# A change to a kernel

A Trainium2 kernel in raw Bass. Each change is traced through the code before it is run; then its result is given, and at the end why.

## The inputs

From the reference program:

~~~python
kernel_name = 'mk_recurrent_d2_jaxref_r4_be57a7'
~~~

The reference program's inputs, by name, type and shape:

~~~text
L0_attn_x: float32 [2, 2048, 256]
L0_attn_Wq: float32 [256, 256]
L0_attn_Wk: float32 [256, 256]
L0_attn_Wv: float32 [256, 256]
L0_attn_Wo: float32 [256, 256]
L0_ffn_router_w: float32 [256, 8]
L0_ffn_w1: float32 [8, 256, 1024]
L0_ffn_w2: float32 [8, 1024, 256]
L1_attn_W_qkv: float32 [256, 3072]
L1_attn_W_out: float32 [1024, 256]
L1_ffn_Wr: float32 [8, 256]
L1_ffn_We: float32 [8, 256, 256]
~~~

## The kernel

This version passes the check below. Parts that the changes do not touch are left out, as marked.

~~~python
from contextlib import ExitStack
import concourse.bass as bass
from concourse import mybir
F32 = mybir.dt.float32
BF16 = mybir.dt.bfloat16
F32R = mybir.dt.float32r
U32 = mybir.dt.uint32
I32 = mybir.dt.int32
ALU = mybir.AluOpType
ACT = mybir.ActivationFunctionType
X = mybir.AxisListType.X
P = 128
B, S, D = 2, 2048, 256
T = B * S
NT = T // P
CH = 512
TC = CH // P
NC = T // CH
KD = D // P
E = 8
H = 16
# ... lines 22 to 27 left out
FT = F // P
# ... lines 29 to 36 left out
PARTS = ((0, 0), (0, 1), (1, 0))
DH = 64
J = H * DH
CAP1 = int(S * 2 / E * 1.5) + 1
def wait(eng, sem, value):
    if isinstance(value, int) and value <= 0:
        return
    eng.wait_ge(sem, value)
# ... lines 45 to 50 left out
class Chain:
    def __init__(self, eng, sem):
        self.eng, self.sem, self.base, self.k = eng, sem, 0, 0
    def link(self, ins):
        self.k += 1
        ins.then_inc(self.sem, 1)
        self.eng.wait_ge(self.sem, self.base + self.k)
# ... lines 58 to 60 left out
    def sb(self, name, shape, dt=F32):
        return self.ctx.enter_context(self.nc.sbuf_tensor(self.prefix + name, shape, dt))
    def ps(self, name, shape, dt=F32):
        return self.ctx.enter_context(self.nc.psum_tensor(self.prefix + name, shape, dt))
    def sem(self, name):
        return self.ctx.enter_context(self.nc.semaphore(self.prefix + name))
def build_constants(nc, keep):
    with ExitStack() as ctx:
        st = Stage(nc, ctx, "c_")
# ... lines 70 to 95 left out
    ch.link(vec.scalar_tensor_tensor(out=equal, in0=equal, scalar=-float(E), in1=keep["expert8"][:, :, :],
                                     op0=ALU.mult, op1=ALU.add))
# ... lines 98 to 126 left out
        ch.link(vec.scalar_tensor_tensor(out=half, in0=out, scalar=-0.5, in1=out, op0=ALU.mult, op1=ALU.mult))
        ch.link(vec.tensor_tensor(half, half, value, ALU.mult))
        ch.link(vec.scalar_tensor_tensor(out=out, in0=half, scalar=1.5, in1=out, op0=ALU.add, op1=ALU.mult))
# ... lines 130 to 133 left out
        ins = vec.bn_stats(stats[:, t, :], src[:, t, :])
# ... lines 135 to 137 left out
        ins = vec.bn_aggr(mv[:, t, :], stats[:, t, :])
# ... lines 139 to 143 left out
        ins = vec.tensor_scalar(dst[:, t, :], src[:, t, :], mv[:, t, 0:1], rstd[:, t:t + 1], ALU.subtract, ALU.mult)
    return ins
def stage_project(nc, io, keep, dram, early):
    with ExitStack() as ctx:
        st = Stage(nc, ctx, "p_")
# ... lines 149 to 156 left out
        half = st.sb("half", [P, 2, TC])
# ... lines 158 to 165 left out
        pst = [st.ps(f"pst{k}", [P, CH]) for k in range(KD)]
# ... lines 167 to 184 left out
        def third(eng, c, m):
            u = c % 2
            eng.wait_ge(second_part, 4 * c + m + 1)
# ... lines 188 to 190 left out
        def _(pool):
# ... lines 192 to 194 left out
            for n, (src, high, low) in enumerate(weight_sets):
                pool.wait_ge(weights_high, n + 1)
                low_part(pool, low, src, high).then_inc(weights_split, 1)
# ... lines 198 to 215 left out
        def _(sp):
            load(sp, 0)
            for n, name in enumerate(("wq", "wk")):
                sp.dma_start(wqk[:, n, :, :], io[name].rearrange("(k p) n -> p k n", p=P)).then_inc(weights_landed[0], 16)
            sp.dma_start(wvr[:, :, 0:D], io["wv"].rearrange("(k p) n -> p k n", p=P)).then_inc(weights_landed[1], 16)
            sp.dma_start(wvr[:, :, D:D + E], io["router0"].rearrange("(k p) n -> p k n", p=P)).then_inc(weights_landed[1], 16)
# ... lines 222 to 234 left out
            def fetch_early(c):
                for m in (0, 2):
                    sp.wait_ge(parts_stored[c % 2][m], 16 * (c // 2 + 1))
                at = slice(c * CH, (c + 1) * CH)
# ... lines 239 to 247 left out
            for u in range(2):
                for m in range(4):
                    sp.wait_ge(parts_stored[u][m], 16 * (NC // 2))
                sp.wait_ge(v_stored[u], 16 * (NC // 2))
            sp.wait_ge(ones_landed, 16)
        @block.vector
        def _(vec):
            vec.memset(keep["zero"][:, :], 0.0)
            ch = Chain(vec, dve_step)
            def normalise(c):
# ... lines 258 to 262 left out
                layer_norm(vec, ch, xin[:, u, :, :], xn[:, u, :, :], stats[:, u, :, :], mv[:, u, :, :], var[:, u, :],
                           half[:, u, :], rstd[:, u, :], spare[:, :], before_write).then_inc(xn_ready, 1)
# ... lines 265 to 271 left out
            def rest_of(c, m):
                wait(vec, parts_ready, 4 * (c - 1) + m + 1)
                vec.wait_ge(first_part, 4 * c + m + 1)
                vec.scalar_tensor_tensor(out=rest[:, m, :], in0=psq[m][:, :], scalar=HD ** -0.5 if m < 2 else 1.0,
                                         in1=parts[:, c % 2, m, 0, :], op0=ALU.mult, op1=ALU.subtract).then_inc(rest_ready, 1)
# ... lines 277 to 289 left out
        def _(act):
            def high_turned(c):
# ... lines 292 to 295 left out
                act.copy(xnt[u][0][:, 1, :], pst[1][:, :]).then_inc(high_ready, 1)
# ... lines 297 to 301 left out
            def second(c, m):
                act.wait_ge(rest_ready, 4 * c + m + 1)
                act.copy(parts[:, c % 2, m, 1, :], rest[:, m, :]).then_inc(second_part, 1)
# ... lines 305 to 313 left out
            for n, (src, high, low) in enumerate(weight_sets):
                act.wait_ge(weights_landed[n], 32)
                act.copy(high, src).then_inc(weights_high, 1)
# ... lines 317 to 372 left out
def attention_plan():
# ... lines 374 to 396 left out
    def wanted(done):
        at = done / total
# ... lines 399 to 438 left out
RING = 3
# ... lines 440 to 455 left out
        st = Stage(nc, ctx, "g_")
# ... lines 457 to 461 left out
def stage_attention(nc, io, keep, dram, early):
# ... lines 463 to 469 left out
    with ExitStack() as ctx:
        st = Stage(nc, ctx, "a_")
# ... lines 472 to 481 left out
        sums = st.sb("sums", [P, CH])
# ... lines 483 to 492 left out
        pss = [st.ps(f"pss{k}", [P, 2, CH]) for k in range(2)]
# ... lines 494 to 498 left out
        s_ready, exp_done, pv_done = st.sem("s_ready"), st.sem("exp_done"), st.sem("pv_done")
# ... lines 500 to 509 left out
        def _(pool):
# ... lines 511 to 521 left out
            for k in range(n):
                pool.dma_start(table[:, k * CH:(k + 1) * CH], keep["zero"][:, :]).then_inc(cleared, 16)
# ... lines 524 to 548 left out
        def _(sp):
# ... lines 550 to 558 left out
            for s, r in plan:
                if s[0] == "S" and s[1] > begun:
                    begun = s[1]
                    if begun + 1 < GROUPS:
                        wait(sp, pv_done, begun * n_pv)
# ... lines 564 to 570 left out
        def _(pe):
            def a_step(s, r):
# ... lines 573 to 575 left out
                u, bank = g % 2, ring[r % RING]
# ... lines 577 to 585 left out
            for s, r in plan:
# ... lines 587 to 623 left out
                elif s[0] == "PV":
# ... lines 625 to 639 left out
                    ins.then_inc(pv_done, 1)
# ... lines 641 to 651 left out
        def _(act):
# ... lines 653 to 660 left out
            for s, r in plan:
# ... lines 662 to 666 left out
                elif s[0] == "S" and s[4] % 2 == 1:
# ... lines 668 to 670 left out
                    wait(act, pv_done, idx // 2 - 1)
                    act.activation(probs[:, idx % 4, :, lo:CH], pss[idx % 2][:, :, lo:CH], ACT.Exp).then_inc(exp_done, 1)
# ... lines 673 to 675 left out
                elif s[0] == "COPY":
                    act.wait_ge(pv_done, pv)
                    if last_o is not None:
                        act.wait_ge(ring_full, last_o + 1)
                    act.copy(sums[:, :], acc[:, :]).then_inc(sums_copied, 1)
# ... lines 681 to 685 left out
        def _(vec):
# ... lines 687 to 689 left out
            den, kept, chosen, clipped, slot = (small[:, k, :] for k in range(5))
# ... lines 691 to 693 left out
            def route(n, r):
# ... lines 695 to 705 left out
                elif n == 5:
                    vec.tensor_copy(onehot16[:, :, :], onehot).then_inc(onehot_ready, 1)
                    vec.tensor_tensor(shifted, L, spread(top[:, :]), ALU.subtract).then_inc(shifted_ready, 1)
# ... lines 709 to 743 left out
                elif n == 20:
                    vec.tensor_scalar(keep["slot_put"][:, :], clipped, SKIP, None, ALU.add).then_inc(slots_ready, 1)
            counts_taken = next(r for s, r in plan if s == ("RT", ROUTE_COUNT)) + 1
            ch.link(vec.memset(neg_parts[:, :, :], 0.0))
            for s, r in plan:
                bank = ring[r % RING]
# ... lines 750 to 764 left out
                elif s[0] == "MT":
# ... lines 766 to 768 left out
                    vec.tensor_copy(neg_rows[:, c % 2, :], bank[0:3 * GH * TC, 0:P // 2].bitcast(BF16)).then_inc(ring_taken, 1)
# ... lines 770 to 780 left out
def stage_experts(nc, io, keep, dram):
    ST = CAP0 // P
    PIECES = 2 * KD
    with ExitStack() as ctx:
        st = Stage(nc, ctx, "e_")
# ... lines 786 to 794 left out
        pst = [st.ps(f"pst{k}", [P, CAP0]) for k in range(KD)]
# ... lines 796 to 802 left out
        y_ready, y_taken, stored = st.sem("y_ready"), st.sem("y_taken"), st.sem("stored")
# ... lines 804 to 812 left out
        def weight_piece(u, m):
            if m < KD:
                return w1[u][:, m, :], w1_r[u][0][:, m, :], w1_r[u][1][:, m, :]
            some = slice((m - KD) * FT // KD, (m - KD + 1) * FT // KD)
            return w2[u][:, some, :], w2_r[u][0][:, some, :], w2_r[u][1][:, some, :]
        def low_piece(eng, e, u, m, ready):
            src, high, low = weight_piece(u, m)
            eng.wait_ge(w_high, PIECES * e + m + 1)
            eng.tensor_tensor(low, src, high.bitcast(F32), ALU.subtract).then_inc(ready, 1)
# ... lines 822 to 835 left out
        def _(pool):
            for e, u, i, last in experts(pool):
# ... lines 838 to 841 left out
                pool.dma_start(dram["expert_out"][bass.ds(e * CAP0, CAP0), :].rearrange("(t p) d -> p t d", p=P),
                               yout[:, :, :]).then_inc(stored, 16)
            pool.wait_ge(stored, 16 * E)
        @block.tensor
        def _(pe):
# ... lines 847 to 855 left out
            for e, u, i, last in experts(pe):
# ... lines 857 to 870 left out
                for t in range(ST):
# ... lines 872 to 879 left out
                    ins.then_inc(y_ready, 1)
        @block.scalar
        def _(act):
            def high_piece(u, m):
                src, high, _ = weight_piece(u, m)
                act.copy(high, src).then_inc(w_high, 1)
            def high_rows(e, u):
# ... lines 887 to 889 left out
                act.copy(rows_r[u][0][:, 1, :], pst[1][:, :]).then_inc(turn_high, 1)
# ... lines 891 to 893 left out
            for e, u, i, last in experts(act):
                for f in range(FT):
# ... lines 896 to 898 left out
                    if f == 0:
                        wait(act, y_ready, ST * (e - 1))
                    act.wait_ge(gelu_ready, FT * e + f + 1)
                    act.copy(hidden[u][0][:, f, :], gelu[:, f % 4, :]).then_inc(h_high, 1)
                    if f in (3, 6) and not last:
                        if f == 3:
                            act.wait_ge(landed[1 - u], 48 * (i + 1 + u))
                            wait(act, y_ready, ST * e)
# ... lines 907 to 912 left out
        def _(vec):
# ... lines 914 to 922 left out
            for e, u, i, last in experts(vec):
                for f in range(FT):
                    vec.wait_ge(h_high, FT * e + f + 1)
                    vec.tensor_tensor(hidden[u][1][:, f, :], gelu[:, f % 4, :], hidden[u][0][:, f, :].bitcast(F32),
                                      ALU.subtract).then_inc(hidden_ready, 1)
                if not last:
                    low_rows(e + 1, 1 - u)
                for t in range(ST):
                    vec.wait_ge(y_ready, ST * e + t + 1)
                    if t == 0:
                        wait(vec, stored, 16 * e)
                    vec.tensor_copy(yout[:, t, :], psy[t % 2][:, :]).then_inc(y_taken, 1)
def stage_join(nc, io, keep, dram):
    with ExitStack() as ctx:
        st = Stage(nc, ctx, "j_")
# ... lines 938 to 942 left out
        ot = st.sb("ot", [P, 2, KD, CH])
        silu = st.sb("silu", [P, 2, TC, D])
        x1 = st.sb("x1", [P, 2, TC, D])
# ... lines 946 to 950 left out
        half = st.sb("half", [P, 2, TC])
# ... lines 952 to 958 left out
        pst = [st.ps(f"pst{k}", [P, CH]) for k in range(KD)]
        psx = [st.ps(f"psx{k}", [P, CH]) for k in range(KD)]
        pss = [st.ps(f"pss{k}", [P, 2, D]) for k in range(2)]
# ... lines 962 to 964 left out
        piece = st.sb("piece", [P, EARLY, J])
        pieces = []
        for k in range(KD):
            for n in range(3):
                at = slice(n * J, (n + 1) * J)
                pieces.append((io["w_qkv"][k * P:(k + 1) * P, at], *(keep["wqkv"][r][:, k, at] for r in range(2))))
            for n in range(E * D // J):
# ... lines 972 to 980 stand in the diff
        o_turned, ot_ready, s_ready, silu_ready = (st.sem("o_turned"), st.sem("ot_ready"), st.sem("s_ready"),
                                                   st.sem("silu_ready"))
        s_taken = st.sem("s_taken")
# ... lines 984 to 996 left out
        def _(sp):
            sp.dma_start(wo[:, :, :], io["wo"].rearrange("(k p) n -> p k n", p=P)).then_inc(weights_landed, 16)
            sp.dma_start(wr[:, :, :], io["router1"].rearrange("(k p) n -> p k n", p=P)).then_inc(weights_landed, 16)
# ... lines 1000 to 1002 left out
            def store(c, u):
                sp.wait_ge(x1_ready, c + 1)
                sp.dma_start(tiles(dram["x1"], c), x1[:, u, :, :]).then_inc(x1_stored[u], 16)
            load(0, 0)
            load(1, 1)
            def load_piece(m):
                into = piece[:, m % EARLY, :]
                if len(pieces[m][0].shape) == 3:
                    into = into.rearrange("p (e d) -> p e d", d=D)
                if m >= EARLY:
                    sp.wait_ge(piece_ready, m - EARLY + 1)
# ... lines 1014 to 1020 stand in the diff
                    load(2 * i + u + 2, u)
            for m in range(EARLY, len(pieces)):
                load_piece(m)
            store(NC - 2, 0)
            store(NC - 1, 1)
# ... lines 1026 to 1032 stand in the diff
                pool.wait_ge(piece_high, m + 1)
                low_part(pool, pieces[m][2], piece[:, m % EARLY, :], pieces[m][1]).then_inc(piece_ready, 1)
            for c in range(NC):
                u = c % 2
# ... lines 1037 to 1039 left out
                for t in range(TC):
                    n = c * TC + t
                    pool.indirect_dma_start(yin[:, u, t, :], None, dram["expert_out"],
                                            bass.IndirectOffsetOnAxis(ap=keep["slot_get"][:, n:n + 1], axis=0)
# ... lines 1044 to 1049 left out
        def _(pe):
# ... lines 1051 to 1059 left out
            def front(c, n, u):
                pe.wait_ge(in_landed[u], 32 * (n + 1))
                wait(pe, ot_ready, c)
# ... lines 1063 to 1069 left out
                pe.wait_ge(ot_ready, c + 1)
# ... lines 1071 to 1092 left out
        def _(act):
            def high_piece(m):
                act.wait_ge(piece_landed[m % EARLY], 16 * (m // EARLY + 1))
                act.copy(pieces[m][1], piece[:, m % EARLY, :]).then_inc(piece_high, 1)
            def take_logits(c):
                act.wait_ge(l_ready, c + 1)
                act.copy(logits[:, :, bass.ds(c * TC, TC)].rearrange("p e t -> p t e"), psl[:, :, :]).then_inc(l_taken, 1)
            def front(c, n, u):
# ... lines 1101 to 1103 left out
                act.copy(ot[:, u, 1, :], pst[1][:, :]).then_inc(ot_ready, 1)
# ... lines 1105 to 1112 left out
            def back(c, n, u):
# ... lines 1114 to 1116 left out
                act.copy(xnt[:, u, 1, :], psx[1][:, :]).then_inc(xnt_ready, 1)
# ... lines 1118 to 1129 left out
        def _(vec):
            ch = Chain(vec, dve_step)
            def front(c, n, u):
# ... lines 1133 to 1142 left out
                vec.tensor_tensor(x1[:, u, :, :], xin[:, u, :, :], silu[:, u, :, :], ALU.add).then_inc(x1_ready, 1)
                vec.wait_ge(x1_ready, c + 1)
                layer_norm(vec, ch, x1[:, u, :, :], xn[:, u, :, :], stats[:, u, :, :], mv[:, u, :, :], var[:, u, :],
                           half[:, u, :], rstd[:, u, :], spare[:, :], lambda: wait(vec, x_turned, ago(c))
# ... lines 1147 to 1149 left out
            vec.wait_ge(l_taken, NC)
# ... lines 1151 to 1155 left out
            ch.link(vec.tensor_tensor(b["both"], b["onehot0"], b["onehot1"], ALU.add))
            vec.tensor_copy(both16[:, :, :], b["both"]).then_inc(onehot_ready, 1)
            vec.tensor_tensor(s["gap"], s["top1"], s["top0"], ALU.subtract).then_inc(gap_ready, 1)
# ... lines 1159 to 1167 left out
            ch.link(vec.tensor_tensor(b["both"], b["onehot0"], b["onehot1"], ALU.add))
            ch.link(vec.tensor_tensor(keep["coef"][:, :, :].rearrange("p t e -> p e t"), b["both"], b["fits"], ALU.mult))
PAIRS = H // 2
# ... lines 1171 to 1188 left out
class Banks:
# ... lines 1190 to 1192 left out
        self.at = {use: n for n, use in enumerate(uses)}
    def bank(self, t, s):
        return self.at[t, s] % self.banks
# ... lines 1196 to 1198 left out
    def filled(self, t, s, kinds):
        return sum(use[1][0] in kinds for use in self.uses[:self.at[t, s] + 1])
    def emptied(self, t, s):
        return sum(EMPTIER[use[1][0]] == EMPTIER[s[0]] for use in self.uses[:self.at[t, s] + 1])
def stage_windows(nc, io, keep, dram, out):
    steps = window_steps()
    ending_steps = [s for s in steps if s[0] != "X"]
    last_steps = [s for s in ending_steps if s[0] not in ("W", "QR", "KR") and s[0] != "R"]
    orders = [steps] * (NT - 2) + [ending_steps, last_steps]
    work = Banks(2, [(-1, ("W", n)) for n in range(6)] +
                 [(t, s) for t in range(NT) for s in orders[t] if s[0] in ("W", "E", "OUT")])
    turns = Banks(3, [(-1, ("R", n)) for n in range(4)] + [(t, s) for t in range(NT) for s in orders[t] if s[0] in ("T", "R")])
    BEFORE_WORK, WORK = 6, 10
    BEFORE_TURNS, TURNS = 4, 12
    with ExitStack() as ctx:
        st = Stage(nc, ctx, "w_")
        wqkv, we, wout = keep["wqkv"], keep["we"], keep["wout"]
        rope = st.sb("rope", [P, 2, 3, DH // 2])
        masks = st.sb("masks", [P, 4, P])
        xnt = st.sb("xnt", [P, 2, KD, P])
        xr = [st.sb(f"xr{r}", [P, 2, KD, P], F32R) for r in range(2)]
        x1 = st.sb("x1", [P, 2, D])
        raw = st.sb("raw", [P, 2, J])
        rot = st.sb("rot", [P, 2, J])
        crossed = st.sb("crossed", [P, 2, J])
# ... lines 1224 to 1239 stand in the diff
        pso = st.ps("pso", [P, 4, P])
        pool_set = st.sem("pool_set")
        x_high, x_ready, turn_high = st.sem("x_high"), st.sem("x_ready"), st.sem("turn_high")
        rope_landed = [st.sem(f"rope_landed{u}") for u in range(2)]
        xt_landed = [st.sem(f"xt_landed{u}") for u in range(2)]
        x1_landed = [st.sem(f"x1_landed{u}") for u in range(2)]
        work_ready, s_ready, t_ready = st.sem("work_ready"), st.sem("s_ready"), st.sem("t_ready")
        work_taken = {w: st.sem("work_taken_" + w) for w in ("act", "dve")}
# ... lines 1248 to 1254 stand in the diff
        dve_step, pool_step = st.sem("dve_step"), st.sem("pool_step")
        keys_cleared = st.sem("keys_cleared")
        block = ctx.enter_context(nc.Block())
        out_rows = out.rearrange("b s d -> (b s) d")
        def tiles(eng):
# ... lines 1260 to 1264 left out
        def heads(ap):
            return ap.rearrange("p (h s x) -> p h s x", s=2, x=DH // 2)
        wide = [P, H, DH // 2]
        def rotary(eng, r, n, table):
            src = raw[:, r, :]
            cos, sin, minus_sin = (rope[:, table, k, :] for k in range(3))
            if n < 2:
                return eng.tensor_tensor(heads(crossed[:, r, :])[:, :, n, :], heads(src)[:, :, 1 - n, :],
                                         (minus_sin, sin)[n].unsqueeze(1).to_broadcast(wide), ALU.mult)
            half = slice((n % 2) * J // 2, (n % 2 + 1) * J // 2)
            if n < 4:
                return eng.tensor_tensor(rot[:, r, half].rearrange("p (h x) -> p h x", x=DH // 2),
                                         src[:, half].rearrange("p (h x) -> p h x", x=DH // 2),
                                         cos.unsqueeze(1).to_broadcast([P, H, DH // 2]), ALU.mult)
            return eng.tensor_tensor(rot[:, r, half], rot[:, r, half], crossed[:, r, half], ALU.add)
        @block.sync
        def _(sp):
            def load_x(at, u):
                sp.dma_start(xnt[:, u, :, :], dram["xnt1"][:, :, bass.ds(at, P)].rearrange("k p n -> p k n")
                             ).then_inc(xt_landed[u], 16)
            def load_rope(at, u):
                sp.dma_start(rope[:, u, :, :], io["rope"][bass.ds(at, P), :, :]).then_inc(rope_landed[u], 16)
# ... lines 1287 to 1289 left out
            for t, u, i, order in tiles(sp):
                at = snap(sp, t * P)
                if not (isinstance(t, int) and t >= NT - 2):
                    ahead = snap(sp, (t + 2) * P)
                    sp.wait_ge(x_ready, t + 1)
                    load_x(ahead, u)
                    sp.wait_ge(q_rotated, 2 * (t + 1))
# ... lines 1297 to 1303 stand in the diff
        def _(pool):
            ch = Chain(pool, pool_step)
            def low_rows(tile, u):
                pool.wait_ge(x_high, tile + 1)
                pool.tensor_tensor(xr[1][:, u, :, :], xnt[:, u, :, :], xr[0][:, u, :, :].bitcast(F32), ALU.subtract
                                   ).then_inc(x_ready, 1)
            def rotate(n, t, taken, table, landed):
                if n == 0:
                    pool.wait_ge(rope_landed[table], landed)
                    wait(pool, work_taken["act"], taken)
                    wait(pool, t_ready, BEFORE_TURNS + TURNS * t)
                    wait(pool, k_rotated, 2 * (t + 1))
                ins = rotary(pool, 1, n, table)
                if n < 4:
                    ch.link(ins)
                else:
                    ins.then_inc(k_rotated, 1)
# ... lines 1321 to 1334 left out
            for t, u, i, order in tiles(pool):
                ch.base, ch.k = start + t * 4, 0
                for s in order:
                    if s[0] == "N":
                        p = s[1]
                        wait(pool, inv_ready, PAIRS * t + p + 1)
# ... lines 1341 to 1343 left out
                        rotate(s[1], t, 6 * (t + 1) + 4, 1 - u, 16 * (i + 1 + u))
                    elif s[0] == "X":
                        low_rows(t + 2, u)
# ... lines 1347 to 1353 stand in the diff
                before = work.before(t, s)
                if before is not None:
                    who = EMPTIER[before[1][0]]
                    pe.wait_ge(gated if who == "gate" else work_taken[who], work.emptied(*before))
                return work.bank(t, s)
            def turn_bank(t, s):
                before = turns.before(t, s)
                if before is not None:
                    pe.wait_ge(turn_taken[EMPTIER[before[1][0]]], turns.emptied(*before))
                return turns.bank(t, s)
            def widths(bank, src, moving):
                pairs = [(k, a, b) for k in range(KD) for a, b in PARTS]
                for m, (k, a, b) in enumerate(pairs):
                    ins = pe.matmul(psw[bank][:, :], xr[a][:, src, k, :], moving(b, k),
                                    start=(m == 0), stop=(m == len(pairs) - 1))
                return ins
            def project(n, bank, src):
                widths(bank, src, lambda r, k: wqkv[r][:, k, n * CH:(n + 1) * CH]).then_inc(work_ready, 1)
            def turn(n, bank, tile):
                pe.wait_ge((q_rotated, k_rotated)[n % 2], 2 * tile + n // 2 + 1)
                for j in range(4):
                    pair = 4 * (n // 2) + j
                    ins = pe.transpose(pst[bank][:, j, :], rot[:, n % 2, pair * P:(pair + 1) * P], keep["identity"][:, :])
                ins.then_inc(t_ready, 1)
            pe.wait_ge(x_ready, 1)
            for n in range(6):
                project(n, work_bank(-1, ("W", n)), 0)
            for n in range(4):
                turn(n, turn_bank(-1, ("R", n)), 0)
            pe.wait_ge(pool_set, 1)
            for t, u, i, order in tiles(pe):
                for s in order:
                    if s[0] == "S":
                        p = s[1]
                        if p % 4 == 0:
                            pe.wait_ge(turn_taken["dve"], 4 * t + 2 * (p // 4) + 2)
# ... lines 1390 to 1396 stand in the diff
                        if s[1] == 0:
                            pe.wait_ge(x_ready, t + 2)
                        project(s[1], bank, 1 - u)
                    elif s[0] == "E":
                        widths(work_bank(t, s), u, lambda r, k: we[r][:, k, 2 * s[1]:2 * s[1] + 2, :]).then_inc(work_ready, 1)
                    elif s[0] == "T":
                        p = s[1]
                        wait(pe, p_ready, PAIRS * t + p + 1)
                        bank = turn_bank(t, s)
                        for e in range(2):
                            for slot in range(2):
                                ins = pe.transpose(pst[bank][:, 2 * e + slot, :], probs[:, p % 4, e, slot * P:(slot + 1) * P],
                                                   keep["identity"][:, :])
                        ins.then_inc(t_ready, 1)
                    elif s[0] == "R":
                        turn(s[1], turn_bank(t, s), t + 1)
                    elif s[0] == "PV":
                        p = s[1]
                        pe.wait_ge(turn_taken["act"], turns.emptied(t, ("T", p)))
                        if p == 0:
                            pe.wait_ge(work_taken["act"], 6 * (t + 1))
                            wait(pe, ot_ready, 2 * t)
                        if p == 4:
                            wait(pe, ot_ready, 2 * t + 1)
                        for slot in range(2):
                            values = v[(t if slot == u else t - 1) % 3]
                            for e in range(2):
                                h = 2 * p + e
                                ins = pe.matmul(pso[e * DH:(e + 1) * DH, p % 4, :], values[:, h * DH:(h + 1) * DH],
                                                pt[:, p % 2, 2 * e + slot, :], start=(slot == 0), stop=(slot == 1))
                        ins.then_inc(pv_done, 1)
                    elif s[0] == "OUT":
                        bank = work_bank(t, s)
# ... lines 1430 to 1436 stand in the diff
            def take_work(n, t):
                act.wait_ge(work_ready, work.filled(t, ("W", n), ("W", "E")))
                half = slice((n % 2) * CH, (n % 2 + 1) * CH)
                if n < 4:
                    wait(act, (q_rotated, k_rotated)[n // 2], 2 * (t + 1))
                    into = raw[:, n // 2, half]
                else:
                    wait(act, pv_done, PAIRS * t)
                    into = v[(t + 1) % 3][:, half]
                act.activation(into, psw[work.bank(t, ("W", n))][:, :], ACT.Copy, scale=-DH ** -0.5 if n < 2 else 1.0
                               ).then_inc(work_taken["act"], 1)
            def high_turned(n, tile):
                bank = turns.bank(tile - 1, ("R", n))
                act.wait_ge(t_ready, turns.filled(tile - 1, ("R", n), ("T", "R")))
                wait(act, s_ready, PAIRS * tile if n >= 2 else PAIRS * (tile - 1) + PAIRS // 2)
                four = slice(4 * (n // 2), 4 * (n // 2) + 4)
                for e in range(2):
                    head = slice(e * DH, (e + 1) * DH)
                    into = ks[head, four, e, tile % 2, :] if n % 2 else qs[head, four, e, :]
                    ins = act.copy(into, pst[bank][head, :, :])
                ins.then_inc(turn_high, 1)
            def high_rows(tile, u, landed):
                act.wait_ge(xt_landed[u], landed)
                act.copy(xr[0][:, u, :, :], xnt[:, u, :, :]).then_inc(x_high, 1)
# ... lines 1461 to 1463 left out
                take_work(n, -1)
            act.wait_ge(keys_cleared, 1)
            for n in range(4):
# ... lines 1467 to 1473 stand in the diff
                        p = s[1]
                        if p == 0:
                            wait(act, inv_ready, PAIRS * t)
                        act.wait_ge(top_ready, PAIRS * t + p + 1)
                        if p >= 4:
                            act.wait_ge(t_ready, turns.filled(t, ("T", p - 4), ("T", "R")))
                        elif t > 0:
                            act.wait_ge(t_ready, turns.filled(t - 1, ("T", p + 4), ("T", "R")))
                        for e in range(2):
                            ins = act.activation(probs[:, p % 4, e, :], pss[p % 2][:, e, :], ACT.Exp, bias=top[:, e, p:p + 1],
# ... lines 1484 to 1487 left out
                    elif s[0] == "T":
                        act.wait_ge(t_ready, turns.filled(t, s, ("T", "R")))
                        wait(act, pv_done, PAIRS * t + max(s[1] - 1, 0))
                        act.copy(pt[:, s[1] % 2, :, :], pst[turns.bank(t, s)][:, :, :]).then_inc(turn_taken["act"], 1)
                    elif s[0] == "R":
# ... lines 1493 to 1495 left out
                        high_rows(t + 2, u, 16 * (i + 2))
                    elif s[0] == "PV" and s[1] % 4 == 3:
                        half = s[1] // 4
# ... lines 1499 to 1505 stand in the diff
                        act.activation(sig[:, :], y[:, :], ACT.Tanh, scale=0.5).then_inc(sig_ready, 1)
        @block.vector
        def _(vec):
# ... lines 1509 to 1516 stand in the diff
            def rotate(n, t, taken, table, landed):
                if n == 0:
                    vec.wait_ge(rope_landed[table], landed)
                    wait(vec, work_taken["act"], taken)
                    wait(vec, t_ready, BEFORE_TURNS + TURNS * t)
                    wait(vec, q_rotated, 2 * (t + 1))
                ins = rotary(vec, 0, n, table)
                if n < 4:
                    ch.link(ins)
                else:
                    ins.then_inc(q_rotated, 1)
            def low_turned(n, tile):
                bank = turns.bank(tile - 1, ("R", n))
                four, slot = slice(4 * (n // 2), 4 * (n // 2) + 4), tile % 2
                vec.wait_ge(turn_high, 4 * tile + n + 1)
                if n % 2:
                    for e in range(2):
                        vec.tensor_copy(ks[(1 - e) * DH:(2 - e) * DH, four, e, slot, :], ks[e * DH:(e + 1) * DH, four, e, slot, :])
                for e in range(2):
                    head, other = slice(e * DH, (e + 1) * DH), slice((1 - e) * DH, (2 - e) * DH)
                    if n % 2 == 0:
# ... lines 1538 to 1544 stand in the diff
                rotate(n, -1, 2, 0, 16)
            for n in range(4):
                low_turned(n, 0)
            start = ch.k
            per_tile = 4 + 4 + 1
            for t, u, i, order in tiles(vec):
                ch.base, ch.k = start + t * per_tile, 0
                for s in order:
                    if s[0] == "S":
                        p = s[1]
                        vec.wait_ge(s_ready, PAIRS * t + p + 1)
# ... lines 1556 to 1560 left out
                    elif s[0] == "N":
                        p = s[1]
                        if p == 0:
                            wait(vec, p_ready, PAIRS * t)
                        wait(vec, exp_ready, PAIRS * t + p + 1)
# ... lines 1566 to 1568 left out
                    elif s[0] == "E":
                        n = s[1]
                        vec.wait_ge(work_ready, work.filled(t, s, ("W", "E")))
                        if n == 0:
                            wait(vec, out_ready, t)
                        for e in range(2):
                            weight = keep["coef"][:, bass.ds(t, 1), 2 * n + e:2 * n + e + 1].rearrange("p t e -> p (t e)")
                            part = psw[work.bank(t, s)][:, e * D:(e + 1) * D]
                            if n == 0 and e == 0:
                                ins = vec.tensor_scalar(y[:, :], part, weight, None, ALU.mult)
                            else:
                                ins = vec.scalar_tensor_tensor(out=y[:, :], in0=part, scalar=weight, in1=y[:, :],
                                                               op0=ALU.mult, op1=ALU.add)
                            if e == 0:
                                ch.link(ins)
                        ins.then_inc(work_taken["dve"], 1)
# ... lines 1585 to 1598 stand in the diff
        "qk_parts": nc.dram_tensor("qk_parts", [2, 3, D, T], BF16).ap(),
        "v": nc.dram_tensor("v_rows", [T, D], F32).ap(),
        "expert_in": nc.dram_tensor("expert_in", [E * CAP0, D], F32).ap(),
        "expert_out": nc.dram_tensor("expert_out", [E * CAP0, D], F32).ap(),
        "attn0": nc.dram_tensor("attn0", [T, D], F32).ap(),
        "xnt1": nc.dram_tensor("xnt1", [KD, P, T], F32).ap(),
        "x1": nc.dram_tensor("x1", [T, D], F32).ap(),
    }
    with ExitStack() as ctx:
        st = Stage(nc, ctx)
        keep = {
            "identity": st.sb("identity", [P, P]),
            "identity16": st.sb("identity16", [P, P], BF16),
            "ones16": st.sb("ones16", [P, P], BF16),
            "zero16": st.sb("zero16", [P, P], BF16),
            "before16": st.sb("before16", [P, P], BF16),
# ... lines 1615 to 1622 left out
            "zero": st.sb("zero", [P, CH]),
# ... lines 1624 to 1626 left out
        with ExitStack() as front:
            keep["xn_all"] = Stage(nc, front).sb("xn_all", [P, NT, D])
            early = EarlyGroup(nc, front)
            stage_project(nc, io, keep, dram, early)
            if upto >= 3:
                stage_attention(nc, io, keep, dram, early)
        if upto >= 4:
# ... lines 1634 to 1640 stand in the diff
            stage_windows(nc, io, keep, dram, out)
    return dram
def declare(nc, inputs):
    import numpy as np
    def turned(a):
        return np.ascontiguousarray(np.asarray(a).T)
# ... lines 1647 to 1656 left out
    io = {k: nc.dram_tensor(f"in_{k}", list(v.shape), mybir.dt.from_np(v.dtype), kind="ExternalInput").ap()
# ... lines 1658 to 1666 left out
def kernel(**inputs):
# ... lines 1668 to 1670 left out
    arrays, io, out = declare(nc, inputs)
# ... lines 1672 to 1674 left out
~~~

## The check

Each version is built for the chip and then run in the instruction-level simulator with its race detector on. The run must end, and the outputs must be finite and agree with the reference within bounds. A version can fail by a data race, a semaphore race, a deadlock, NaN or inf, wrong values, a read of memory that it has not written, or a refusal by the build. The simulator fills memory that was never written with NaN and refuses most reads of bytes that still belong to an earlier tile.

## Change 1, to the kernel above

~~~diff
--- before.py
+++ after.py
@@ -972,9 +972,13 @@
                 es = slice(n * J // D, (n + 1) * J // D)
                 pieces.append((io["we"][es, k * P:(k + 1) * P, :].rearrange("e p d -> p e d"),
                                *(keep["we"][r][:, k, es, :].rearrange("p e d -> p (e d)") for r in range(2))))
-        piece_turns = {0: (0, 1, 2), 1: (3, 4, 5), NC - 2: (6, 7), NC - 1: (8, 9)}
+        for n in range(2):
+            some = slice(n * PAIRS // 2, (n + 1) * PAIRS // 2)
+            pieces.append((io["w_out"][n * H * DH // 2:(n + 1) * H * DH // 2, :].rearrange("(k p) d -> p k d", p=P),
+                           *(keep["wout"][r][:, some, :].rearrange("p k d -> p (k d)") for r in range(2))))
+        piece_turns = {0: (0, 1, 2), 1: (3, 4, 5), NC - 2: (6, 7), NC - 1: (8, 9, 10, 11)}
         piece_landed = [st.sem(f"piece_landed{m}") for m in range(EARLY)]
-        piece_high, piece_ready, wout_landed = st.sem("piece_high"), st.sem("piece_ready"), st.sem("wout_landed")
+        piece_high, piece_ready = st.sem("piece_high"), st.sem("piece_ready")
         weights_landed = st.sem("weights_landed")
         in_landed = [st.sem(f"in_landed{u}") for u in range(2)]
         y_landed = [st.sem(f"y_landed{u}") for u in range(2)]
@@ -1014,7 +1018,6 @@
                 sp.dma_start(into, pieces[m][0]).then_inc(piece_landed[m % EARLY], 16)
             for m in range(EARLY):
                 load_piece(m)
-            sp.dma_start(keep["wout"][:, :, :], io["w_out"].rearrange("(k p) n -> p k n", p=P)).then_inc(wout_landed, 16)
             with sp.Fori(0, NC // 2 - 1) as i:
                 for u in range(2):
                     store(2 * i + u, u)
@@ -1026,7 +1029,6 @@
             for u in range(2):
                 sp.wait_ge(x1_stored[u], 16 * (NC // 2))
                 sp.wait_ge(xnt_stored[u], 16 * (NC // 2))
-            sp.wait_ge(wout_landed, 16)
         @block.gpsimd
         def _(pool):
             def low_piece(m):
@@ -1224,16 +1226,15 @@
         v = [st.sb(f"v{k}", [P, J]) for k in range(3)]
         qs = st.sb("qs", [P, PAIRS, 2, P], F32R)
         ks = st.sb("ks", [P, PAIRS, 2, 2, P], F32R)
-        kl = st.sb("kl", [P, PAIRS, 2, 2, P], F32R)
+        kl = st.sb("kl", [P, PAIRS, 2, P], F32R)
         top = st.sb("top", [P, 2, PAIRS])
         rows = st.sb("rows", [P, 2, PAIRS])
         inv = st.sb("inv", [P, 2, PAIRS])
         probs = st.sb("probs", [P, 4, 2, 2 * P])
         pt = st.sb("pt", [P, 2, 4, P])
-        ot = st.sb("ot", [P, PAIRS, P])
+        ot = [st.sb(f"ot{r}", [P, PAIRS, P], F32R) for r in range(2)]
         y = st.sb("y", [P, D])
         sig = st.sb("sig", [P, D])
-        res = st.sb("res", [P, 2, D])
         psw = [st.ps(f"psw{k}", [P, CH]) for k in range(2)]
         pss = [st.ps(f"pss{k}", [P, 2, 2 * P]) for k in range(2)]
         pst = [st.ps(f"pst{k}", [P, 4, P]) for k in range(3)]
@@ -1248,7 +1249,7 @@
         turn_taken = {w: st.sem("turn_taken_" + w) for w in ("act", "dve")}
         top_ready, exp_ready, inv_ready, p_ready = (st.sem("top_ready"), st.sem("exp_ready"), st.sem("inv_ready"),
                                                     st.sem("p_ready"))
-        pv_done, ot_ready, y_ready, out_ready = st.sem("pv_done"), st.sem("ot_ready"), st.sem("y_ready"), st.sem("out_ready")
+        pv_done, ot_high, ot_ready, y_ready, out_ready = st.sem("pv_done"), st.sem("ot_high"), st.sem("ot_ready"), st.sem("y_ready"), st.sem("out_ready")
         q_rotated, k_rotated = st.sem("q_rotated"), st.sem("k_rotated")
         sig_ready, gated = st.sem("sig_ready"), st.sem("gated")
         stored = [st.sem(f"stored{u}") for u in range(2)]
@@ -1297,7 +1298,7 @@
                     sp.wait_ge(k_rotated, 2 * (t + 1))
                     load_rope(ahead, u)
                 sp.wait_ge(out_ready, t + 1)
-                sp.dma_start(out_rows[bass.ds(at, P), :], res[:, u, :]).then_inc(stored[u], 16)
+                sp.dma_start(out_rows[bass.ds(at, P), :], x1[:, u, :]).then_inc(stored[u], 16)
             for u in range(2):
                 sp.wait_ge(stored[u], 16 * (NT // 2))
         @block.gpsimd
@@ -1347,7 +1348,7 @@
                     elif s[0] == "OUT":
                         pool.wait_ge(gated, t + 1)
                         pool.wait_ge(x1_landed[u], 16 * (i + 1))
-                        pool.tensor_tensor(res[:, u, :], res[:, u, :], x1[:, u, :], ALU.add).then_inc(out_ready, 1)
+                        pool.tensor_tensor(x1[:, u, :], sig[:, :], x1[:, u, :], ALU.add).then_inc(out_ready, 1)
         @block.tensor
         def _(pe):
             def work_bank(t, s):
@@ -1390,7 +1391,8 @@
                         wait(pe, exp_ready, PAIRS * t + max(p - 1, 0))
                         for e in range(2):
                             pe.matmul(pss[p % 2][:, e, :], qs[:, p, e, :], ks[:, p, e, :, :], start=True, stop=False)
-                            ins = pe.matmul(pss[p % 2][:, e, :], qs[:, p, e, :], kl[:, p, e, :, :], start=False, stop=True)
+                            head = slice(e * DH, (e + 1) * DH)
+                            ins = pe.matmul(pss[p % 2][:, e, :], qs[head, p, e, :], kl[head, p, :, :], start=False, stop=True)
                         ins.then_inc(s_ready, 1)
                     elif s[0] == "W":
                         bank = work_bank(t, s)
@@ -1430,7 +1432,10 @@
                         for p in range(PAIRS):
                             if p % 4 == 0:
                                 wait(pe, ot_ready, 2 * t + p // 4 + 1)
-                            ins = pe.matmul(psw[bank][:, 0:D], ot[:, p, :], wout[:, p, :], start=(p == 0), stop=(p == PAIRS - 1))
+                            for a, b in PARTS:
+                                ins = pe.matmul(psw[bank][:, 0:D], ot[a][:, p, :], wout[b][:, p, :],
+                                                start=(p == 0 and (a, b) == PARTS[0]),
+                                                stop=(p == PAIRS - 1 and (a, b) == PARTS[-1]))
                         ins.then_inc(y_ready, 1)
         @block.scalar
         def _(act):
@@ -1467,7 +1472,7 @@
                 high_turned(n, 0)
             act.wait_ge(pool_set, 1)
             for t, u, i, order in tiles(act):
-                wait(act, out_ready, t - 1)
+                wait(act, stored[u], 16 * i)
                 act.dma_start(x1[:, u, :], dram["x1"][bass.ds(t * P, P), :]).then_inc(x1_landed[u], 16)
                 for s in order:
                     if s[0] == "S":
@@ -1499,7 +1504,7 @@
                         wait(act, pv_done, PAIRS * t + s[1] + 1)
                         if half == 0:
                             wait(act, y_ready, t)
-                        act.copy(ot[:, 4 * half:4 * half + 4, :], pso[:, :, :]).then_inc(ot_ready, 1)
+                        act.copy(ot[0][:, 4 * half:4 * half + 4, :], pso[:, :, :]).then_inc(ot_high, 1)
                     elif s[0] == "G":
                         act.wait_ge(work_taken["dve"], 4 * (t + 1))
                         wait(act, out_ready, t)
@@ -1509,8 +1514,8 @@
             ch = Chain(vec, dve_step)
             for two in range(0, PAIRS, 2):
                 vec.tensor_copy(ks[:, two:two + 2, :, 1, :], keep["zero"][:, :])
-            for one in range(PAIRS):
-                ins = vec.tensor_copy(kl[:, one, :, :, :], keep["zero"][:, :])
+            for four in range(0, PAIRS, 4):
+                ins = vec.tensor_copy(kl[:, four:four + 4, 1, :], keep["zero"][:, :])
             ins.then_inc(keys_cleared, 1)
             vec.wait_ge(keys_cleared, 1)
             vec.wait_ge(pool_set, 1)
@@ -1538,7 +1543,7 @@
                         ins = vec.tensor_tensor(qs[other, four, e, :], pst[bank][head, :, :],
                                                 qs[head, four, e, :].bitcast(F32), ALU.subtract)
                     else:
-                        ins = vec.tensor_tensor(kl[head, four, e, slot, :], pst[bank][head, :, :],
+                        ins = vec.tensor_tensor(kl[head, four, slot, :], pst[bank][head, :, :],
                                                 ks[head, four, e, slot, :].bitcast(F32), ALU.subtract)
                 ins.then_inc(turn_taken["dve"], 1)
             for n in range(6):
@@ -1585,14 +1590,19 @@
                         vec.wait_ge(work_taken["dve"], 4 * t + n + 1)
                     elif s[0] == "R":
                         low_turned(s[1], t + 1)
+                    elif s[0] == "PV" and s[1] % 4 == 3:
+                        half = s[1] // 4
+                        four = slice(4 * half, 4 * half + 4)
+                        vec.wait_ge(ot_high, 2 * t + half + 1)
+                        vec.tensor_tensor(ot[1][:, four, :], pso[:, :, :], ot[0][:, four, :].bitcast(F32), ALU.subtract
+                                          ).then_inc(ot_ready, 1)
                     elif s[0] == "G":
                         vec.wait_ge(sig_ready, t + 1)
                         ch.link(vec.scalar_tensor_tensor(out=sig[:, :], in0=sig[:, :], scalar=1.0, in1=y[:, :],
                                                          op0=ALU.add, op1=ALU.mult))
                     elif s[0] == "OUT":
                         wait(vec, y_ready, t + 1)
-                        wait(vec, stored[u], 16 * i)
-                        vec.scalar_tensor_tensor(out=res[:, u, :], in0=psw[work.bank(t, s)][:, 0:D], scalar=0.5, in1=sig[:, :],
+                        vec.scalar_tensor_tensor(out=sig[:, :], in0=psw[work.bank(t, s)][:, 0:D], scalar=0.5, in1=sig[:, :],
                                                  op0=ALU.mult, op1=ALU.mult).then_inc(gated, 1)
 def make_program(nc, io, out, upto=7):
     dram = {
@@ -1634,7 +1644,7 @@
             stage_experts(nc, io, keep, dram)
         keep["wqkv"] = [st.sb(f"wqkv{r}", [P, KD, 3 * J], F32R) for r in range(2)]
         keep["we"] = [st.sb(f"we{r}", [P, KD, E, D], F32R) for r in range(2)]
-        keep["wout"] = st.sb("wout", [P, PAIRS, D])
+        keep["wout"] = [st.sb(f"wout{r}", [P, PAIRS, D], F32R) for r in range(2)]
         if upto >= 5:
             stage_join(nc, io, keep, dram)
         if upto >= 7:
~~~

### Trace

1. Hunks, in order.
- Join, `pieces`: two `w_out` entries added (10 becomes 12); `piece_turns` gains 10 and 11; `wout_landed`, its DMA and its end wait go.
- Windows, buffers: `kl` loses its `e` dimension; `ot` becomes two F32R tensors; `res` goes; `ot_high` is added.
- SP stores `x1[:, u, :]`; pool adds `sig` into `x1` in place.
- PE `S`: the low matmul contracts over `head`, 64 partitions. PE `OUT`: three F32R products per pair.
- Act: the `x1` load waits on `stored[u]`; `ot[0]` is copied with `ot_high`.
- Vec: `kl` clearing, `low_turned`, a new `PV` branch incrementing `ot_ready`, `OUT` writing `sig` without its `stored` wait.
- `keep["wout"]` becomes two F32R tensors.

2. Shapes of the new pieces. `w_out` is [1024, 256]. For n=0 the rows are 0:512, for n=1 512:1024; the rearrange gives [128, 4, 256]. `load_piece` sees three dimensions and views the [128, 1024] slot as [128, 4, 256]. `some` is 0:4, then 4:8, and `p k d -> p (k d)` gives 1024. The row (k p) with k = pair matches the `p` index of `ot[a][:, p, :]` and the former load. Both copies of `wout` are wholly written, the high by `act.copy`, the low by `low_part`.

3. Does piece loading stall? The diff leaves `EARLY` unprinted. Pieces 3 to 5 belong to turn 1, while SP loads from `EARLY` on only after its loop of stores up to tile 5; the passing order therefore needs EARLY of at least 6. With 6, pieces 10 and 11 wait `piece_ready` 5 and 6, which turns 0 and 1 supply. Slots 4 and 5 are then reused, and `high_piece` waits `piece_landed` at 16*(10//6+1) = 32. Turns run in ascending m, so `piece_high` m+1 fits. A larger `EARLY` weakens the waits. The lines that call the turns on act and pool are left out.

4. The removed `wout_landed` wait guarded the arrival of the single tensor. Arrival is now guarded inside by `piece_landed`, and the windows read the products after the join block, as with `wqkv` and `we`, whose last pieces 8 and 9 have the same turn.

5. `kl` content. `low_turned` writes `kl[head, four, slot, :]` for n=1 and 3, e=0 and 1: partitions 0:64 and 64:128, pairs 0:4 and 4:8. At tile 0 that fills all of slot 0. Slot 1 is cleared by `kl[:, four:four + 4, 1, :]`, 4*128 = 512 columns from `zero` [P, 512], the same element count as the `ks` clearing beside it. So the first `S`, which reads `kl[head, p, :, :]`, meets no unwritten bytes.

6. `kl` arithmetic. Formerly `kl` for e was zero outside head e, so the 128-row product was q_high·k_low over that head. `qs[head, p, e, :]` holds the high part (act) and the other half the low part (vec). Contracting 64 rows gives the same sum. Operands: lhsT [64, 128], rhs [64, 256], both from partition 0 or both from 64, both F32R. Output [128, 256].

7. Could row tiles collide in a bank? `pss[p % 2]` is one bank. The order is full 128-row, rows 0:64, full 128-row, rows 64:128. The Trainium skill's PSUM page warns of two writes from different row tiles into one bank and quadrant. The two half-height matmuls are never adjacent: between them is a matmul occupying all rows, and the TensorE page states that matmuls start and complete in program order. The next pair uses the other bank. A full-height matmul and its neighbour share rows, so they are not disjoint concurrent tiles. The e=1 `start=True` clears bits only after the e=0 group is complete.

8. `kl` overwriting. At tile t, vec's `R` n=1 writes pairs 0:4 after `turn_high`; act there waited `s_ready` 8t+4, covering pairs 0 to 3. For n=3 it waited 8(t+1). `s_ready` rides on the last matmul, the e=1 `kl` read. No early write remains.

9. `ot` and `pso`. Tile 0: act copies `ot[0]` after `pv_done` 4, `ot_high`=1; vec waits 2*0+0+1 = 1, subtracts, `ot_ready`=1. PE at p=4 waits 1, so both readers have left the bank. Half 1: `ot_high`=2, `ot_ready`=2; `OUT` waits 1 then 2. Tile 1 PE p=0 waits 2. Act and vec never read `pso` together, since vec follows act's completion. The subtraction has one PSUM and one SBUF input, which is legal.

10. Is the old `ot[1]` still being read when vec overwrites it? Act waits `y_ready` t before half 0, and vec's `ot_high` wait inherits that. `y_ready` follows the last of 24 matmuls.

11. Can the new vec wait close a cycle? Vec at `PV` 3 waits act at the same step, which waits PE at that step; PE waits `T` results and `ot_ready` of earlier steps. All engines walk the same `order`, and each printed dependence points to the same step in PE, act, vec direction or earlier. `OUT` needs `PV` 7, which is also wanted by the old code before `OUT`.

12. `Chain` counts: per tile vec links four rotations, four `E`, one `G`, equal to `per_tile` 9. The new instructions use other semaphores, so `dve_step` stays aligned.

13. `sig` lifetime. Tile t: Tanh, vec `G` linked, vec `OUT` in place, `gated`, pool reads, `out_ready` t+1. Tile t+1's Tanh follows `wait(act, out_ready, t)` with t+1 there. Vec touches `sig` again only after `sig_ready`. `y` is likewise re-written after `out_ready`.

14. `x1` lifetime. t=0,1: the wait is 0. t=2: `stored[0]` 16, tile 0's store, which followed `out_ready` 1 and pool's write. t=31: i=15, 240, the fifteen earlier odd stores. The sixteenth cannot increment first, as it needs this load. It also subsumes the removed `out_ready` t-1.

15. Space. Windows change: `wout` +8 KiB, `kl` −8, `ot` +4, `res` −2, so +2 KiB. Printed bytes: weights 98304, constants 3584, window tensors 103360, in all 205248 against about 212,800 usable. That leaves about 7,600 for the left-out `keep` entries, which are small routing tables where named (`coef` 1 KiB, `slot_get` indices). The join grows 8 KiB; its total cannot be formed. PSUM stays at 2+2+3+1 = 8 banks.

16. `OUT` products: PARTS (0,0), (0,1), (1,0) with start on the first of p=0 and stop on the last of p=7; both operands F32R. The dropped low·low term is tiny.

17. Weighing: no printed line yields a race or stall. Residual risk is space in the join and a builder rule on half-height F32R matmuls. The riskiest new access is vec's second read of `pso`, closed by `vec.wait_ge(ot_high, 2 * t + half + 1)` and by `ot_ready` moving to vec. The forecast is a pass.

Verdict before the run: it passes the check (chance of passing: 82 in 100).

### Result

The version failed with a data race.

~~~text
PsumBankConflict: PSUM bank conflict (core 0): PE WRITE(w_pss0) and the earlier PE WRITE(w_pss0) both use PSUM bank 2, partitions 0-31, and nothing orders them: the earlier instruction is PE instruction #6490 and engine PE is only synchronized with PE instructions through #6480. PSUM collision: two Tensor Engine matmuls from different row tiles (stationary operands at SBUF partitions 0 and 64, tiling mode 64x128) write the same PSUM bank quadrant (partitions 0-127 and 0-127) without ordering. The PE array runs different row tiles of one tiling mode concurrently; on trn2 this is NRT error 1004 (PSUM_COLLISION) at 4 or more fp32 columns per matmul and silently wrong sums at 1-2 columns.
Prior Instruction I-19477 :  PE Matmult out=[dt.float32@w_pss0_set:[[512, 128], [1, 256]]] in=[dt.float32r@w_kl_set:[[2048, 64], [1, 256]], dt.float32r@w_qs_set:[[2048, 64], [1, 128]]] start_tensor_calc=False stop_tensor_calc=True tile_size=(64, 128) tile_position=(0, 0) 
Current Instruction I-19479 :  PE Matmult out=[dt.float32@w_pss0_set+256:[[512, 128], [1, 256]]] in=[dt.float32r@w_kl_set+131072:[[2048, 64], [1, 256]], dt.float32r@w_qs_set+131200:[[2048, 64], [1, 128]]] start_tensor_calc=False stop_tensor_calc=True tile_size=(64, 128) tile_position=(64, 0)  update:S[w_s_ready]++1
~~~

## Trying a fix

The message names two writes to `w_pss0`: I-19477, rows 0-63 at `tile_position=(0, 0)`, and I-19479, rows 64-127 at (64, 0), offset 256. These are the e=0 and e=1 low products; the changed line `qs[head, p, e, :], kl[head, p, :, :]` made both 64 rows high. Their outputs share one bank and all quadrants. Step 7 cleared them because a full-height matmul lies between, but queue order gives no completion order between row tiles, and PE is synchronized only through #6480, before #6490. A repair can make the second wait for the first to complete. Separate banks would change the layout that the act exp and likely left-out vec lines read; restoring the wide `kl` adds 8192 bytes to step 15's 205248, passing about 212,800. No other printed matmul changed to half height.

~~~diff
--- before.py
+++ after.py
@@ -1252,4 +1252,5 @@
         pv_done, ot_high, ot_ready, y_ready, out_ready = st.sem("pv_done"), st.sem("ot_high"), st.sem("ot_ready"), st.sem("y_ready"), st.sem("out_ready")
         q_rotated, k_rotated = st.sem("q_rotated"), st.sem("k_rotated")
+        low_done = st.sem("low_done")
         sig_ready, gated = st.sem("sig_ready"), st.sem("gated")
         stored = [st.sem(f"stored{u}") for u in range(2)]
@@ -1393,5 +1394,9 @@
                             pe.matmul(pss[p % 2][:, e, :], qs[:, p, e, :], ks[:, p, e, :, :], start=True, stop=False)
                             head = slice(e * DH, (e + 1) * DH)
+                            if e == 1:
+                                pe.wait_ge(low_done, PAIRS * t + p + 1)
                             ins = pe.matmul(pss[p % 2][:, e, :], qs[head, p, e, :], kl[head, p, :, :], start=False, stop=True)
+                            if e == 0:
+                                ins.then_inc(low_done, 1)
                         ins.then_inc(s_ready, 1)
                     elif s[0] == "W":
~~~

The e=0 low matmul of pair p makes the count 8t+p+1, and the e=1 low matmul waits for exactly that, so no cycle arises and the next increment comes after the wait. Reuse of the bank at p+2 is already ordered by `exp_ready`, which follows `s_ready`. One more semaphore is used and no memory. The remaining risk is a later fault that this early stop hid, in `ot`, `sig` or `x1`; their printed counts hold, so a pass is likely. Chance of passing: 88 in 100.

The patched version passed the check.

The passing run confirms that the `low_done` wait orders the two row tiles, and the rest of the change passed with it; the patched version was not run on a chip. It is a cure that makes PE wait between the two low products. "queue order gives no completion order between row tiles" is false: completion is in program order, but overlap is not excluded. That `exp_ready` follows `s_ready` rests partly on left-out lines.

## Why change 1 failed

The deciding rule is on the Trainium skill's PSUM page: different row tiles may not access one bank at the same time, and software must synchronise them. Before the change both low products spanned 128 partitions, so there were no row tiles. The page measured error 1004 for such pairs at 4 or more columns. Whether the full-height matmul between them keeps a chip clear was not run.

The trace in hindsight. Step 7 went wrong. It raised exactly this suspicion, cited the right warning, and closed it with "The two half-height matmuls are never adjacent" and "matmuls start and complete in program order".

Adjacency is not part of the rule. Program order of starts and ends does not exclude overlap either: the Trainium skill's TensorE page shows row tiles starting about 4 ns apart while still in program order. That a full-height matmul between acts as a barrier was assumed.

The printed code already showed one bank for both values of `e`, start partitions 0 and 64, and no wait between them; step 6 had even written down those partitions.

Steps 6, 9, 14 and 15 recount correctly: the `kl` arithmetic, the `ot_high` chain, the `stored[u]` values, and the 205248 bytes with about 7,600 left. Step 17 is false where it carries step 7 on: "no printed line yields a race or stall" does not hold. It also ranked the `pso` read as the riskiest access; the shared `pss` bank was. Step 11's general sentence is too wide: at `S` act waits on `top_ready` for the same pair, which vec probably raises in left-out lines, so the direction there is PE, vec, act. Its conclusion that the new wait closes no cycle stands, as the patched run ended.

To carry over. When a change narrows a matmul's contraction to a partition slice, list the start partitions of the operands that write each PSUM bank. Two different row tiles of one tiling mode that write the same quadrant of one bank need real synchronisation or separate banks; queue order and a full-height matmul between them were not accepted here.
